# Last Toeplitz block of each half in the long-convolution stage as a single fp32 matmul for heads 4 to 63, with its weight buffer, semaphore and waits

A Trainium2 kernel in raw Bass, reviewed for correctness before it was run.

## The reference

~~~python
import numpy as np
import jax
import jax.numpy as jnp
def _softmax(x, axis=-1):
    return jax.nn.softmax(x, axis=axis)
def _gelu(x):
    return jax.nn.gelu(x, approximate=True)
def _silu(x):
    return jax.nn.silu(x)
def _sigmoid(x):
    return jax.nn.sigmoid(x)
def _layernorm(x, axis=-1, eps=1e-05):
    m = jnp.mean(x, axis=axis, keepdims=True)
    v = jnp.var(x, axis=axis, keepdims=True)
    return (x - m) / jnp.sqrt(v + eps)
def _scatter_add(tgt, idx, src, axis=0):
    return tgt.at[idx].add(src)
def _segment_sum(src, seg, n):
    return jax.ops.segment_sum(src, seg, n)
kernel_name = 'mk_cond_resid_d2_seqx_r4_750a0d'
def setup_inputs(seed: int=0):
    np.random.seed(seed)
    _w = jnp.asarray
    def _rec_inputs():
        import jax
        import jax.numpy as jnp
        _rk = jax.random.key(seed)
        x = -0.000125 + 0.9999 * jax.random.normal(jax.random.fold_in(_rk, 1), (128, 64, 1024), jnp.float32)
        _lenS = 64 - jax.random.randint(jax.random.fold_in(_rk, 7), (128,), 0, max(1, 64 // 4) + 1, jnp.int32)
        _lenS2 = 64 - jax.random.randint(jax.random.fold_in(_rk, 8), (128,), 0, max(1, 64 // 4) + 1, jnp.int32)
        itok_B_6_15 = jax.random.randint(jax.random.fold_in(_rk, 11), (128,), 6, 16, jnp.int32)
        itok_B_78_3631 = jax.random.randint(jax.random.fold_in(_rk, 12), (128,), 78, 908, jnp.int32)
        return (x, itok_B_6_15, itok_B_78_3631)
    x, itok_B_6_15, itok_B_78_3631 = _rec_inputs()
    def _L0_cond_setup():
        import jax, jax.numpy as jnp
        import numpy as np
        B, S, D_IN, D_OUT = (4, 512, 1024, 1024)
        RANK, MAX_LORAS = (16, 32)
        key = jax.random.key(seed)
        ks = jax.random.split(key, 6)
        x = jax.random.normal(ks[0], (B, S, D_IN), dtype=jnp.float32)
        adapter_ids = jax.random.randint(ks[1], (B,), 0, MAX_LORAS)
        base_weight = jax.random.normal(ks[2], (D_OUT, D_IN), dtype=jnp.float32) * D_IN ** (-0.5)
        base_bias = jax.random.normal(ks[3], (D_OUT,), dtype=jnp.float32) * 0.01
        lora_A_w = jax.random.normal(ks[4], (MAX_LORAS, RANK, D_IN), dtype=jnp.float32) * D_IN ** (-0.5)
        lora_B_w = jax.random.normal(ks[5], (MAX_LORAS, D_OUT, RANK), dtype=jnp.float32) * RANK ** (-0.5)
        return {'x': x, 'adapter_ids': adapter_ids, 'base_weight': base_weight, 'base_bias': base_bias, 'lora_A_w': lora_A_w, 'lora_B_w': lora_B_w}
    _L0_cond_all = _L0_cond_setup()
    _L0_cond_in = {k: v for k, v in _L0_cond_all.items() if k in ('base_weight', 'base_bias', 'lora_A_w', 'lora_B_w')}
    del _L0_cond_all
    def _L1_cond_setup():
        import math
        import jax, jax.numpy as jnp
        import numpy as np
        B, H, N, L = (16, 64, 64, 1024)
        DT_MIN, DT_MAX = (0.001, 0.1)
        def _get_kernel(log_dt, C, log_A_real, A_imag, length):
            dt = jnp.exp(log_dt)
            Cc = C[..., 0] + 1j * C[..., 1]
            A = -jnp.exp(log_A_real) + 1j * A_imag
            dtA = A * dt[:, None]
            Ct = Cc * (jnp.exp(dtA) - 1.0) / A
            P = dtA[:, :, None] * jnp.arange(length, dtype=jnp.float32)
            K = 2.0 * jnp.einsum('hn,hnl->hl', Ct, jnp.exp(P)).real
            return K
        key = jax.random.key(seed)
        ks = jax.random.split(key, 5)
        u = jax.random.normal(ks[0], (B, H, L), dtype=jnp.float32)
        log_dt = jax.random.uniform(ks[1], (H,), dtype=jnp.float32) * (math.log(DT_MAX) - math.log(DT_MIN)) + math.log(DT_MIN)
        C = jax.random.normal(ks[2], (H, N, 2), dtype=jnp.float32)
        log_A_real = jnp.log(0.5 * jnp.ones((H, N), dtype=jnp.float32))
        A_imag = math.pi * jnp.broadcast_to(jnp.arange(N, dtype=jnp.float32), (H, N))
        D = jax.random.normal(ks[3], (H,), dtype=jnp.float32)
        length = jax.random.randint(ks[4], (B,), 1, L + 1, dtype=jnp.int32)
        return {'u': u, 'log_dt': log_dt, 'C': C, 'log_A_real': log_A_real, 'A_imag': A_imag, 'D': D, 'length': length}
    _L1_cond_all = _L1_cond_setup()
    _L1_cond_in = {k: v for k, v in _L1_cond_all.items() if k in ('log_dt', 'C', 'log_A_real', 'A_imag', 'D')}
    del _L1_cond_all
    return {'x': x, 'itok_B_6_15': itok_B_6_15, 'itok_B_78_3631': itok_B_78_3631, 'L0_cond_base_weight': _L0_cond_in['base_weight'], 'L0_cond_base_bias': _L0_cond_in['base_bias'], 'L0_cond_lora_A_w': _L0_cond_in['lora_A_w'], 'L0_cond_lora_B_w': _L0_cond_in['lora_B_w'], 'L1_cond_log_dt': _L1_cond_in['log_dt'], 'L1_cond_C': _L1_cond_in['C'], 'L1_cond_log_A_real': _L1_cond_in['log_A_real'], 'L1_cond_A_imag': _L1_cond_in['A_imag'], 'L1_cond_D': _L1_cond_in['D']}
def reference(x, itok_B_6_15, itok_B_78_3631, L0_cond_base_weight, L0_cond_base_bias, L0_cond_lora_A_w, L0_cond_lora_B_w, L1_cond_log_dt, L1_cond_C, L1_cond_log_A_real, L1_cond_A_imag, L1_cond_D):
    import jax
    import jax.numpy as jnp
    def _L0_cond_ref(x, adapter_ids, base_weight, base_bias, lora_A_w, lora_B_w):
        import jax, jax.numpy as jnp
        import numpy as np
        B, S, D_IN, D_OUT = (4, 512, 1024, 1024)
        RANK, MAX_LORAS = (16, 32)
        result = jnp.einsum('bsd,od->bso', x, base_weight) + base_bias
        A = lora_A_w[adapter_ids]
        Bw = lora_B_w[adapter_ids]
        h = jnp.einsum('bsd,brd->bsr', x, A)
        lora_out = jnp.einsum('bsr,bor->bso', h, Bw)
        result = result + lora_out
        return result.astype(x.dtype)
    def _L1_cond_ref(u, log_dt, C, log_A_real, A_imag, D, length):
        import math
        import jax, jax.numpy as jnp
        import numpy as np
        B, H, N, L = (16, 64, 64, 1024)
        DT_MIN, DT_MAX = (0.001, 0.1)
        def _get_kernel(log_dt, C, log_A_real, A_imag, length):
            dt = jnp.exp(log_dt)
            Cc = C[..., 0] + 1j * C[..., 1]
            A = -jnp.exp(log_A_real) + 1j * A_imag
            dtA = A * dt[:, None]
            Ct = Cc * (jnp.exp(dtA) - 1.0) / A
            P = dtA[:, :, None] * jnp.arange(length, dtype=jnp.float32)
            K = 2.0 * jnp.einsum('hn,hnl->hl', Ct, jnp.exp(P)).real
            return K
        Bq, Hq, Lq = u.shape
        K = _get_kernel(log_dt, C, log_A_real, A_imag, Lq)
        n = 2 * Lq
        kf = jnp.fft.rfft(K, n=n)
        uf = jnp.fft.rfft(u, n=n)
        y = jnp.fft.irfft(uf * kf[None], n=n)[..., :Lq]
        y = y + u * D[:, None]
        mask = (jnp.arange(Lq)[None, :] < length[:, None]).astype(u.dtype)
        return y * mask[:, None, :]
    x = x + _L0_cond_ref(x, itok_B_6_15, L0_cond_base_weight, L0_cond_base_bias, L0_cond_lora_A_w, L0_cond_lora_B_w)
    x = x + _L1_cond_ref(x, L1_cond_log_dt, L1_cond_C, L1_cond_log_A_real, L1_cond_A_imag, L1_cond_D, itok_B_78_3631)
    return x
_drawn_inputs = setup_inputs
def setup_inputs(seed=0):
    import zlib
    import numpy as np
    out = dict(_drawn_inputs(seed))
    spreads = {'L1_cond_log_A_real': (-0.6931471824645996, 0.2)}
    factors = {'L0_cond_base_bias': 8.0}
    for name, (base, spread) in spreads.items():
        noise = np.random.default_rng([zlib.crc32(name.encode()), seed]).standard_normal(out[name].shape)
        drawn = base * np.exp(spread * noise) if base else spread * noise
        out[name] = jnp.asarray(drawn.astype(out[name].dtype))
    for name, factor in factors.items():
        out[name] = (out[name] * factor).astype(out[name].dtype)
    return out
~~~

## The kernel before

This version passed the check below.

Parts that the change does not touch are left out, as marked.

~~~python
import math
import concourse.bass as bass
from concourse import mybir
F32 = mybir.dt.float32
F32R = mybir.dt.float32r
BF16 = mybir.dt.bfloat16
I32 = mybir.dt.int32
ALU = mybir.AluOpType
ACT = mybir.ActivationFunctionType
P = 128
BANK = 512
TWO_PI_1 = 6.28125
TWO_PI_2 = math.floor((2 * math.pi - TWO_PI_1) * 2 ** 20) / 2 ** 20
TWO_PI_3 = 2 * math.pi - TWO_PI_1 - TWO_PI_2
LN2_1 = 0.693359375
LN2_2 = math.log(2) - LN2_1
ROUNDER = 1.5 * 2 ** 23
PI_BELOW = 3.1415925
def lora_s4d_kernel(nc, x_t, ids, lengths, w_t, bias_t, lora_a, lora_b, log_dt, c_re, c_im,
                    log_a_re, a_im, d_skip, out):
    n_groups = x_t.shape[0]
    NT = w_t.shape[0]
    L = NT * P
    n_adapters, rank, _ = lora_b.shape
    batch = ids.shape[1]
    G = batch // n_groups
    GH = G // 2
    heads = log_dt.shape[1]
    N = heads * G
    NH = N // 2
    R2 = GH * rank
    n_state = log_a_re.shape[0]
    assert 2 * R2 == P and N == BANK and 2 * n_state == P and L == 1024
    K_LOW = 32
    K_HIGH = L // K_LOW
    CH = 8
    n_chunks = heads // CH
    KPAD = P
    KROW = KPAD + L
    HQ = 4
    O_BANKS = 4
    x1_d = nc.dram_tensor("x1_scratch", [2 * n_groups, P, heads * NT * GH], F32, kind="Internal").ap()
    k_d = nc.dram_tensor("filter_scratch", [heads, KROW], F32, kind="Internal").ap()
    cursor = [((nc.sbuf_base + 63) // 64) * 64]
    def place(name, shape, dt, at=None):
        size = 2 if dt is BF16 else 4
        for n in shape[1:]:
            size *= n
        where = cursor[0] if at is None else at
        if at is None:
            cursor[0] = (where + size + 63) // 64 * 64
        assert where + size <= nc.sbuf_usable_end, (name, where + size)
        return nc.alloc_sbuf_tensor_at(name, shape, dt, offset=where)
    ids_sb = place("ids_sb", [1, batch], I32)
    bias_sb = place("bias_sb", [P, NT], F32)
    len_i = place("len_i", [P, batch], I32)
    len_f = place("len_f", [P, batch], F32)
    l_of = place("l_of", [P, NT], F32)
    mask = place("mask", [P, NT, batch], BF16)
    d_sb = place("d_sb", [1, heads], F32)
    zeros = place("zeros", [heads, KPAD], F32)
    kg_at = cursor[0]
    tiny_names = ["ldt", "lar", "aim", "cre", "cim", "dt", "ea", "xr", "yi", "th", "em1", "turns",
                  "red", "sn", "s2", "cm1", "cs", "nr", "ni", "inv", "t1", "t2", "qr", "qi", "ctr",
                  "cti", "p_cos", "p_sin"]
    tiny = {n: place("k_" + n, [P, heads], F32) for n in tiny_names}
    pow2_i = place("pow2_i", [P, heads], I32)
    low_k = place("low_k", [P, K_LOW], F32)
    high_k = place("high_k", [P, K_HIGH], F32)
    kg = {n: place("kg_" + n, [P, CH, K_LOW], F32)
          for n in ["ang", "arg_hi", "arg_lo", "turns", "sn", "s2", "cs", "mag_hi", "mag_lo",
                    "g", "f", "tmp"]}
    k_sb = place("k_sb", [K_HIGH, CH, K_LOW], F32)
    cursor[0] = max(cursor[0], kg_at + HQ * L * 4)
    w_at = cursor[0]
    w_hi = place("w_hi", [P, NT, NT, P], F32R)
    w_lo = place("w_lo", [P, NT, NT, P], F32R)
    x_raw_at = cursor[0]
    x_raw = [place(f"x_raw{i}", [P, NT, N], F32) for i in range(2)]
    x_split_at = cursor[0]
    x_hi = place("x_hi", [P, NT, N], F32R)
    x_lo = place("x_lo", [P, NT, N], F32R)
    x1_sb = place("x1_sb", [P, 2, heads, NT, GH], F32)
    a_raw = place("a_raw", [P, G, NT, rank], F32)
    a_st = place("a_st", [P, NT, 2, 2, R2], F32R)
    b_raw = place("b_raw", [R2, 2, NT, P], F32)
    b_st = place("b_st", [P, 2, NT, P], F32R)
    own = place("own", [R2, 2, heads, GH], BF16)
    h_low = place("h_low", [R2, N], F32)
    h_own = place("h_own", [R2, N], F32)
    hh = place("hh", [P, N], F32R)
    hl = place("hl", [P, N], F32R)
    W_RAW = 4
    w_raw = [place(f"w_raw{i}", [P, NT, P], F32, at=x_raw_at + NT * N * 4 + i * NT * P * 4)
             for i in range(W_RAW)]
    u_raw = [place(f"u_raw{i}", [P, 2 * n_groups, HQ, NT, GH], F32, at=x_raw_at + i * NT * N * 4) for i in range(2)]
    cursor[0] = w_at
    t_hi, t_lo, u_hi, u_lo = [], [], [], []
    for i in range(2):
        t_hi.append(place(f"t_hi{i}", [P, NT, P], F32R))
        t_lo.append(place(f"t_lo{i}", [P, NT, P], F32R))
        u_hi.append(place(f"u_hi{i}", [P, NT + 1, batch], F32R))
        u_lo.append(place(f"u_lo{i}", [P, NT + 1, batch], F32R))
        if i == 0:
            w_tiles_under_head0 = -(-(cursor[0] - w_at) // (NT * P * 4))
    t_raw = [place("t_raw0", [P, HQ, NT, P], F32, at=kg_at), place("t_raw1", [P, HQ, NT, P], F32)]
    assert cursor[0] <= x_raw_at
    cursor[0] = x_split_at
    OUT_BUFS = 3
    y_sb = [place(f"y_sb{i}", [P, NT, batch], F32) for i in range(2)]
    out_sb = [place(f"out_sb{i}", [P, NT, batch], F32) for i in range(OUT_BUFS)]
    acc = nc.alloc_psum_tensor("acc", [P, 8, BANK], F32)
    H_BANK = O_BANKS
    K_BANK = O_BANKS + 2
    sem = nc.alloc_semaphore
    ld_x = [sem(f"ld_x{i}") for i in range(2)]
    X0_PARTS = 4
    ld_x0 = [sem(f"ld_x0_{i}") for i in range(X0_PARTS)]
    W0_PARTS = 2
    ld_w0 = [sem(f"ld_w0_{i}") for i in range(W0_PARTS)]
    ld_w = [sem(f"ld_w{i}") for i in range(W_RAW)]
    ld_ids, ld_bias, ld_len, ld_k = sem("ld_ids"), sem("ld_bias"), sem("ld_len"), sem("ld_k")
    ld_a, ld_b = sem("ld_a"), sem("ld_b")
    ld_u = [sem(f"ld_u{i}") for i in range(2)]
    ld_t = [sem(f"ld_t{i}") for i in range(2)]
    st_x1, st_k, st_pad = sem("st_x1"), sem("st_k"), sem("st_pad")
    st_last = sem("st_last")
    st_out = [sem(f"st_out{i}") for i in range(OUT_BUFS)]
    c_whi, c_xhi, c_ahi, c_bhi, c_hhi, c_uhi, c_thi = (sem("c_" + n) for n in
                                                      ["whi", "xhi", "ahi", "bhi", "hhi", "uhi", "thi"])
    c_wlo, c_xlo, c_alo, c_blo, c_hlo, c_ulo, c_tlo = (sem("c_" + n) for n in
                                                      ["wlo", "xlo", "alo", "blo", "hlo", "ulo", "tlo"])
    c_last = sem("c_last")
    c_w0hi, c_w0lo = sem("c_w0hi"), sem("c_w0lo")
    c_hlow, c_uhi_early = sem("c_hlow"), sem("c_uhi_early")
    c_hown, c_x1, c_y, c_mask, c_zero = sem("c_hown"), sem("c_x1"), sem("c_y"), sem("c_mask"), sem("c_zero")
    p_iota, p_own, p_out = sem("p_iota"), sem("p_own"), sem("p_out")
    m_h, m_xfree, m_o, m_k, m_y = sem("m_h"), sem("m_xfree"), sem("m_o"), sem("m_k"), sem("m_y")
    f_args, f_funcs, f_factors, f_taken = sem("f_args"), sem("f_funcs"), sem("f_factors"), sem("f_taken")
    v_chain = sem("v_chain")
    def r32(ap):
        return ap.bitcast(F32)
    def reversed_cols(t):
        return t[:, :, ::-1]
    LAST = n_groups - 1
    def y_bank(h):
        return (O_BANKS + 2 * h) % 8
    def w_loaded(t):
        return 16 * (t // W_RAW + (t % W_RAW > 0))
    def a_part(half, part):
        return a_st[:, :, half, part, :].rearrange("p t (g r) -> p g t r", r=rank)
    def u_part(parts, h, g0, g1):
        return parts[h % 2][:, 1:, g0 * G:g1 * G].rearrange("p t (g b) -> p t g b", b=GH)
    def u_source(h, g0, g1):
        return u_raw[h // HQ % 2][:, 2 * g0:2 * g1, h % HQ, :, :].rearrange("p g t b -> p t g b")
    def x1_source(h):
        return x1_sb[:, :, h, :, :].rearrange("p a t b -> p t a b")
    def u_loaded(q):
        return 16 * (q // 2 + 1 + (q % 2 == 0))
    def products(hi_lo_weights, hi_lo_moving):
        (whi, wlo), (mhi, mlo) = hi_lo_weights, hi_lo_moving
        return [(whi, mhi), (whi, mlo), (wlo, mhi)]
    FUNCS_PRE, FUNCS_CHUNK = 3, 6
    with nc.Block() as block:
        @block.sync
        def _(sp):
            def load_x(g):
                sp.dma_start(x_raw[g % 2][:, :, :].rearrange("p t n -> p (t n)"), x_t[g]).then_inc(ld_x[g % 2], 16)
            def load_x0(part):
                w = NT // X0_PARTS
                sp.dma_start(x_raw[0][:, part * w:(part + 1) * w, :].rearrange("p t n -> p (t n)"),
                             x_t[0, :, part * w * N:(part + 1) * w * N]).then_inc(ld_x0[part], 16)
            def adapter_of(g, i):
                b = g * G + i
                row = sp.value_load(ids_sb[0:1, b:b + 1], min_val=0, max_val=n_adapters - 1)
                return bass.DynSlice(row, 1)
            def load_a(g, i, row):
                sp.dma_start(a_raw[:, i, :, :].rearrange("p t r -> p (t r)"),
                             lora_a[row, :, :].rearrange("a p n -> (a p) n")).then_inc(ld_a, 16)
            def load_b(g, i, row):
                half, j = divmod(i, GH)
                sp.dma_start(b_raw[j * rank:(j + 1) * rank, half, :, :].rearrange("p t n -> p (t n)"),
                             lora_b[row, :, :].rearrange("a r n -> (a r) n")).then_inc(ld_b, 16)
            def load_adapters(g):
                sp.wait_ge(c_alo, 2 * g)
                sp.wait_ge(c_blo, g)
                for i in range(G):
                    row = adapter_of(g, i)
                    load_a(g, i, row)
                    load_b(g, i, row)
            def load_w(t):
                if t >= W_RAW:
                    if t == W_RAW:
                        sp.wait_ge(c_w0lo, W0_PARTS)
                    else:
                        sp.wait_ge(c_wlo, t - W_RAW)
                sp.dma_start(w_raw[t % W_RAW][:, :, :].rearrange("p t n -> p (t n)"), w_t[t])\
                  .then_inc(ld_w[t % W_RAW], 16)
            def load_t(q):
                if q >= 2:
                    sp.wait_ge(c_tlo, HQ * (q - 1))
                src = bass.AP(k_d.tensor, q * HQ * KROW + KPAD - (P - 1), [[1, P], [KROW, HQ], [1, L]])
                sp.dma_start(t_raw[q % 2][:, :, :, :].rearrange("p h t n -> p h (t n)"), src).then_inc(ld_t[q % 2], 16)
            def load_u(q, g0=0, g1=n_groups):
                if q >= 2:
                    sp.wait_ge(p_out, HQ * (q - 1))
                w = HQ * NT * GH
                sp.dma_start(u_raw[q % 2][:, 2 * g0:2 * g1, :, :, :].rearrange("p g h t b -> p g (h t b)"),
                             x1_d[2 * g0:2 * g1, :, q * w:(q + 1) * w].rearrange("g p w -> p g w")).then_inc(ld_u[q % 2], 16)
            for part in range(X0_PARTS):
                if part < W0_PARTS:
                    w = NT // W0_PARTS
                    sp.dma_start(w_raw[0][:, part * w:(part + 1) * w, :].rearrange("p t n -> p (t n)"),
                                 w_t[0, :, part * w * P:(part + 1) * w * P]).then_inc(ld_w0[part], 16)
                load_x0(part)
                if part == 0:
                    sp.dma_start(ids_sb[:, :], ids).then_inc(ld_ids, 16)
            sp.wait_ge(ld_ids, 16)
            load_w(1)
            rows = [adapter_of(0, i) for i in range(G)]
            for i, row in enumerate(rows):
                load_a(0, i, row)
            load_w(2)
            for i, row in enumerate(rows):
                load_b(0, i, row)
            for t in range(3, W_RAW):
                load_w(t)
            sp.dma_start(bias_sb[:, :], bias_t).then_inc(ld_bias, 16)
            sp.dma_start(tiny["ldt"][:, :], bass.AP(log_dt.tensor, 0, [[0, P], [1, heads]])).then_inc(ld_k, 16)
            for half in range(2):
                part = slice(half * n_state, (half + 1) * n_state)
                for n, src in (("lar", log_a_re), ("aim", a_im), ("cre", c_re), ("cim", c_im)):
                    sp.dma_start(tiny[n][part, :], src).then_inc(ld_k, 16)
            sp.dma_start(d_sb[:, :], d_skip).then_inc(ld_k, 16)
            sp.dma_start(len_i[:, :], bass.AP(lengths.tensor, 0, [[0, P], [1, batch]])).then_inc(ld_len, 16)
            for t in range(W_RAW, NT):
                load_w(t)
            sp.wait_ge(c_zero, 1)
            sp.dma_start(k_d[:, 0:KPAD], zeros[:, :]).then_inc(st_pad, 16)
            sp.wait_ge(c_wlo, NT - 1)
            load_x(1)
            for g in range(n_groups):
                if g + 1 < n_groups:
                    load_adapters(g + 1)
                if 2 <= g < 2 + n_chunks:
                    c = g - 2
                    sp.wait_ge(f_taken, c + 1)
                    dst = bass.AP(k_d.tensor, c * CH * KROW + KPAD, [[K_LOW, K_HIGH], [KROW, CH], [1, K_LOW]])
                    sp.dma_start(dst, k_sb[:, :, :]).then_inc(st_k, 16)
                if g == n_groups - 1:
                    sp.wait_ge(c_x1, NT * g)
                    sp.wait_ge(st_x1, 16 * g)
                    load_u(0, 0, g)
                    sp.wait_ge(st_k, 16 * n_chunks)
                    sp.wait_ge(st_pad, 16)
                    load_t(0)
                sp.wait_ge(c_x1, NT * (g + 1))
                sp.dma_start(x1_d[2 * g:2 * g + 2].rearrange("a p w -> p a w"),
                             x1_sb[:, :, :, :, :].rearrange("p a h t b -> p a (h t b)")).then_inc(st_x1, 16)
                if g + 2 < n_groups:
                    load_x(g + 2)
            sp.wait_ge(m_o, NT * n_groups)
            load_t(1)
            sp.wait_ge(st_x1, 16 * n_groups)
            load_u(0, n_groups - 1, n_groups)
            load_u(1)
            for h in range(heads - 1):
                sp.wait_ge(p_out, h + 1)
                sp.dma_start(out[h], out_sb[h % OUT_BUFS][:, :, :].rearrange("p t b -> p (t b)"))\
                  .then_inc(st_out[h % OUT_BUFS], 16)
                q, r = divmod(h, HQ)
                if r == HQ - 1 and q + 2 < heads // HQ:
                    load_u(q + 2)
                    load_t(q + 2)
            for half in range(2):
                tiles = slice(half * NT // 2, (half + 1) * NT // 2)
                sp.wait_ge(c_last, half + 1)
                sp.dma_start(out[heads - 1, :, tiles.start * batch:tiles.stop * batch],
                             out_sb[(heads - 1) % OUT_BUFS][:, tiles, :].rearrange("p t b -> p (t b)"))\
                  .then_inc(st_last, 16)
# ... lines 281 to 284 left out
        def _(act):
            def copy(dst, src):
                return act.activation(dst, src, ACT.Copy)
            def split_w0(part):
                act.wait_ge(ld_w0[part], 16)
                ks = slice(part * NT // W0_PARTS, (part + 1) * NT // W0_PARTS)
                copy(w_hi[:, 0, ks, :], w_raw[0][:, ks, :]).then_inc(c_w0hi, 1)
            def split_w(t):
                act.wait_ge(ld_w[t % W_RAW], w_loaded(t))
                copy(w_hi[:, t, :, :], w_raw[t % W_RAW][:, :, :]).then_inc(c_whi, 1)
            def split_x(g, t):
                if g == 0:
# ... lines 297 to 299 left out
                if g > 0:
                    act.wait_ge(m_xfree, NT * (g - 1) + t + 1)
                copy(x_hi[:, t, :], x_raw[g % 2][:, t, :]).then_inc(c_xhi, 1)
            def split_a(g):
                act.wait_ge(ld_a, 16 * G * (g + 1))
                if g > 0:
                    act.wait_ge(m_h, g)
                for half in range(2):
                    copy(a_part(half, 0), a_raw[:, half * GH:(half + 1) * GH, :, :]).then_inc(c_ahi, 1)
            def split_b(g):
                act.wait_ge(ld_b, 16 * G * (g + 1))
                if g > 0:
                    act.wait_ge(m_o, NT * g)
                copy(b_st[0:R2, :, :, :], b_raw[:, :, :, :]).then_inc(c_bhi, 1)
            def split_h(g):
                act.wait_ge(m_h, g + 1)
                copy(h_low[:, :], acc[R2:P, H_BANK + g % 2, :]).then_inc(c_hlow, 1)
                act.wait_ge(c_hown, g + 1)
                if g > 0:
                    act.wait_ge(m_o, NT * g)
                for rows in (slice(0, R2), slice(R2, P)):
                    copy(hh[rows, :], h_own[:, :]).then_inc(c_hhi, 1)
            def filter_pre():
                act.wait_ge(ld_k, 16 * 10)
                act.wait_ge(f_args, 1)
                act.activation(tiny["th"][:, :], tiny["xr"][:, :], ACT.Tanh, scale=0.5).then_inc(f_funcs, 1)
                act.wait_ge(f_args, 2)
                act.activation(tiny["sn"][:, :], tiny["red"][:, :], ACT.Sin).then_inc(f_funcs, 1)
                act.activation(tiny["s2"][:, :], tiny["red"][:, :], ACT.Sin, scale=0.5).then_inc(f_funcs, 1)
            def filter_chunk(c):
                act.wait_ge(f_args, 2 + 3 * c + 1)
                act.activation(kg["mag_hi"][:, :, :], kg["arg_hi"][:, :, :], ACT.Exp).then_inc(f_funcs, 1)
                act.activation(kg["mag_lo"][:, :, :], kg["arg_lo"][:, :, :], ACT.Exp).then_inc(f_funcs, 1)
                for i in range(2):
                    act.wait_ge(f_args, 2 + 3 * c + 2 + i)
                    act.activation(kg["sn"][:, :, :], kg["ang"][:, :, :], ACT.Sin).then_inc(f_funcs, 1)
                    act.activation(kg["s2"][:, :, :], kg["ang"][:, :, :], ACT.Sin, scale=0.5).then_inc(f_funcs, 1)
            for part in range(W0_PARTS):
                split_w0(part)
                for t in range(part * NT // 4, (part + 1) * NT // 4):
                    split_x(0, t)
            for t in range(W0_PARTS * NT // 4, NT):
                split_x(0, t)
            split_w(1)
            split_a(0)
            split_w(2)
            split_b(0)
            split_h(0)
            for t in range(3, NT):
                split_w(t)
            for g in range(n_groups):
                if g == 0:
                    filter_pre()
                if 1 <= g <= n_chunks:
                    filter_chunk(g - 1)
                if g + 1 < n_groups:
                    split_a(g + 1)
                    for t in range(NT):
                        split_x(g + 1, t)
                    split_b(g + 1)
                    split_h(g + 1)
            def free_parts(h):
                if h == 0:
                    act.wait_ge(m_o, NT * (n_groups - 1) + w_tiles_under_head0)
                elif h == 1:
                    act.wait_ge(m_o, NT * n_groups)
                else:
                    act.wait_ge(m_y, h - 1)
            def split_t(h):
                q, r = divmod(h, HQ)
                act.wait_ge(ld_t[q % 2], 16 * (q // 2 + 1))
                copy(t_hi[h % 2][:, :, :], reversed_cols(t_raw[q % 2][:, r, :, :])).then_inc(c_thi, 1)
            def split_u_early(h):
                act.wait_ge(ld_u[0], 16)
                copy(u_part(u_hi, h, 0, LAST), u_source(h, 0, LAST)).then_inc(c_uhi_early, 1)
            def split_u(h):
                q, r = divmod(h, HQ)
                if q == 0:
                    act.wait_ge(c_x1, NT * n_groups)
                    copy(u_part(u_hi, h, LAST, n_groups), x1_source(h)).then_inc(c_uhi, 1)
                else:
                    act.wait_ge(ld_u[q % 2], u_loaded(q))
                    copy(u_part(u_hi, h, 0, n_groups), u_source(h, 0, n_groups)).then_inc(c_uhi, 1)
            for h in range(heads):
                free_parts(h)
                split_t(h)
                if h < HQ:
                    split_u_early(h)
                split_u(h)
        @block.vector
        def _(dve):
            links = [0]
            def link(ins):
                links[0] += 1
                ins.then_inc(v_chain, 1)
                dve.wait_ge(v_chain, links[0])
            def minus_hi(dst, src, hi):
                return dve.tensor_tensor(dst, src, r32(hi), ALU.subtract)
            def split_w0(part):
                dve.wait_ge(c_w0hi, part + 1)
                ks = slice(part * NT // W0_PARTS, (part + 1) * NT // W0_PARTS)
                minus_hi(w_lo[:, 0, ks, :], w_raw[0][:, ks, :], w_hi[:, 0, ks, :]).then_inc(c_w0lo, 1)
            def split_w(t):
                dve.wait_ge(c_whi, t)
                minus_hi(w_lo[:, t, :, :], w_raw[t % W_RAW][:, :, :], w_hi[:, t, :, :]).then_inc(c_wlo, 1)
            def split_x(g, t):
                dve.wait_ge(c_xhi, NT * g + t + 1)
                minus_hi(x_lo[:, t, :], x_raw[g % 2][:, t, :], x_hi[:, t, :]).then_inc(c_xlo, 1)
            def split_a(g):
                for half in range(2):
                    dve.wait_ge(c_ahi, 2 * g + half + 1)
                    minus_hi(a_part(half, 1), a_raw[:, half * GH:(half + 1) * GH, :, :],
                             a_part(half, 0)).then_inc(c_alo, 1)
            def split_b(g):
                dve.wait_ge(c_bhi, g + 1)
                minus_hi(b_st[R2:P, :, :, :], b_raw[:, :, :, :], b_st[0:R2, :, :, :]).then_inc(c_blo, 1)
            def keep_own(g):
                if g == 0:
                    dve.wait_ge(p_own, 3)
                dve.wait_ge(c_hlow, g + 1)
                link(dve.tensor_tensor(h_low[:, :], acc[0:R2, H_BANK + g % 2, :], h_low[:, :], ALU.add))
                dve.tensor_tensor(h_own[:, :], h_low[:, :], own[:, :, :, :].rearrange("p a h b -> p (a h b)"),
                                  ALU.mult).then_inc(c_hown, 1)
            def split_h(g):
                dve.wait_ge(c_hhi, 2 * g + 1)
                for rows in (slice(0, R2), slice(R2, P)):
                    minus_hi(hl[rows, :], h_own[:, :], hh[0:R2, :]).then_inc(c_hlo, 1)
            def make_x1(g, t):
                if g == 0 and t == 0:
                    dve.wait_ge(ld_bias, 16)
                if g > 0 and t == 0:
                    dve.wait_ge(st_x1, 16 * g)
                dve.wait_ge(m_o, NT * g + t + 1)
                dve.scalar_tensor_tensor(
                    out=x1_sb[:, :, :, t, :].rearrange("p a h b -> p (a h) b"),
                    in0=acc[:, (NT * g + t) % O_BANKS, :].rearrange("p (c b) -> p c b", b=GH),
                    scalar=bias_sb[:, t:t + 1],
                    in1=x_raw[g % 2][:, t, :].rearrange("p (c b) -> p c b", b=GH),
                    op0=ALU.add, op1=ALU.add).then_inc(c_x1, 1)
            def make_mask():
                dve.wait_ge(ld_len, 16)
# ... lines 441 to 554 left out
            def filter_evac(c):
# ... lines 556 to 558 left out
                link(dve.tensor_copy(k_sb[:, :, :].rearrange("a h b -> a (h b)"),
                                     acc[0:K_HIGH, K_BANK + c % 2, 0:CH * K_LOW]))
                first = k_sb[0:1, :, 0:1].rearrange("a h b -> a (h b)")
                dve.tensor_tensor(first, first, d_sb[0:1, c * CH:(c + 1) * CH], ALU.add).then_inc(f_taken, 1)
            def split_t(h):
                q, r = divmod(h, HQ)
                dve.wait_ge(c_thi, h + 1)
                minus_hi(t_lo[h % 2][:, :, :], reversed_cols(t_raw[q % 2][:, r, :, :]),
                         t_hi[h % 2][:, :, :]).then_inc(c_tlo, 1)
            def split_u_early(h):
# ... lines 569 to 571 left out
            def split_u(h):
                dve.wait_ge(c_uhi, h + 1)
                g0, src = (LAST, x1_source(h)) if h < HQ else (0, u_source(h, 0, n_groups))
                minus_hi(u_part(u_lo, h, g0, n_groups), src, u_part(u_hi, h, g0, n_groups)).then_inc(c_ulo, 1)
            dve.memset(zeros[:, :], 0.0).then_inc(c_zero, 1)
# ... lines 577 to 590 left out
            for g in range(n_groups):
# ... lines 592 to 601 left out
                for t in range(2, NT - 2):
                    make_x1(g, t)
                    if g == 0 and t == 3:
                        filter_factors()
                if g < LAST:
# ... lines 607 to 628 left out
            def finish_half(half):
# ... lines 630 to 638 left out
                dve.tensor_tensor(out_sb[h % OUT_BUFS][:, tiles, :].rearrange("p t (g b) -> p t g b", b=GH),
                                  y.rearrange("p t (g b) -> p t g b", b=GH),
                                  u_source(h, 0, n_groups)[:, tiles, :, :], ALU.add).then_inc(c_last, 1)
            for h in range(heads):
                if h == 1:
# ... lines 644 to 646 left out
                if h >= 1:
                    split_t(h)
                    if h < HQ:
                        split_u_early(h)
                split_u(h)
# ... lines 652 to 656 left out
        def _(pool):
# ... lines 658 to 669 left out
            for h in range(heads - 1):
                q, r = divmod(h, HQ)
                pool.wait_ge(c_y, h + 1)
                if r == 0:
# ... lines 674 to 678 left out
                                   y_sb[h % 2][:, :, :].rearrange(view, b=GH),
                                   u_source(h, 0, n_groups), ALU.add).then_inc(p_out, 1)
        @block.tensor
        def _(pe):
            def adapters_down(g):
                pe.wait_ge(c_alo, 2 * (g + 1))
                for half in range(2):
                    cols = slice(half * NH, (half + 1) * NH)
                    for t in range(NT):
                        for i, m in enumerate((x_hi, x_lo)):
                            mm = pe.matmul(acc[:, H_BANK + g % 2, cols],
                                           a_st[:, t, half, :, :].rearrange("p k r -> p (k r)"), m[:, t, cols],
                                           start=t == 0 and i == 0, stop=t == NT - 1 and i == 1)
                mm.then_inc(m_h, 1)
            def base(g, t):
                n = NT * g + t
                if n >= O_BANKS:
                    pe.wait_ge(c_x1, n - O_BANKS + 1)
                if g == 0 and t > 0:
                    pe.wait_ge(c_wlo, t)
                for k in range(NT):
                    if g == 0 and t == 0 and k % (NT // W0_PARTS) == 0:
                        pe.wait_ge(c_w0lo, k * W0_PARTS // NT + 1)
                    if t == 0:
                        pe.wait_ge(c_xlo, NT * g + k + 1)
                    pairs = products((w_hi[:, t, k, :], w_lo[:, t, k, :]), (x_hi[:, k, :], x_lo[:, k, :]))
                    for i, (w, m) in enumerate(pairs):
                        mm = pe.matmul(acc[:, n % O_BANKS, :], w, m, start=k == 0 and i == 0, stop=False)
                    if t == NT - 1:
                        mm.then_inc(m_xfree, 1)
            def adapters_up(g, t):
                if t == 0:
                    pe.wait_ge(c_blo, g + 1)
                    pe.wait_ge(c_hlo, 2 * (g + 1))
                    pe.wait_ge(c_hhi, 2 * (g + 1))
                for half in range(2):
                    cols = slice(half * NH, (half + 1) * NH)
                    for i, m in enumerate((hh, hl)):
                        mm = pe.matmul(acc[:, (NT * g + t) % O_BANKS, cols], b_st[:, half, t, :], m[:, cols],
                                       start=False, stop=half == 1 and i == 1)
                mm.then_inc(m_o, 1)
            def filters(c):
                pe.wait_ge(f_factors, c + 1)
                if c >= 2:
                    pe.wait_ge(f_taken, c - 1)
                for h in range(CH):
                    mm = pe.matmul(acc[0:K_HIGH, K_BANK + c % 2, h * K_LOW:(h + 1) * K_LOW],
                                   kg["g"][:, h, :], kg["f"][:, h, :], start=True, stop=True)
                mm.then_inc(m_k, 1)
            for g in range(n_groups):
                lag = 2 if g == 0 else 1
                for t in range(lag):
                    base(g, t)
                adapters_down(g)
                for t in range(lag, NT):
                    base(g, t)
                    adapters_up(g, t - lag)
                    if t == NT - 2 and 1 <= g <= n_chunks:
                        filters(g - 1)
                for t in range(NT - lag, NT):
                    adapters_up(g, t)
            HALF = NT // 2
            for h in range(heads):
                if h < 2:
                    pe.wait_ge(c_zero, 1 + 2 * (h + 1))
                if h == 2:
                    pe.wait_ge(c_x1, NT * n_groups)
                pe.wait_ge(c_tlo, h + 1)
                pe.wait_ge(c_ulo, h + 1 + min(h + 1, HQ))
                if h >= 4:
                    pe.wait_ge(c_y, h - 3)
                for half in range(2):
                    bank = acc[:, y_bank(h) + half, :]
                    blocks = range(HALF * (half + 1))
                    for d in blocks:
                        first = max(d, HALF * half)
                        end = HALF * (half + 1)
                        if end - first == 1:
                            first -= 1
                        src = slice(first - d + 1, end - d + 1)
                        cols = slice((first - HALF * half) * batch, (end - HALF * half) * batch)
                        t_pair = (t_hi[h % 2][:, d, :], t_lo[h % 2][:, d, :])
                        u_pair = (u_hi[h % 2][:, src, :], u_lo[h % 2][:, src, :])
                        for i, (w, m) in enumerate(products(t_pair, u_pair)):
                            mm = pe.matmul(bank[:, cols], w, m.rearrange("p t b -> p (t b)"),
                                           start=d == 0 and i == 0, stop=d == blocks[-1] and i == 2)
                    if half == 1 or h == heads - 1:
                        mm.then_inc(m_y, 1)
def kernel(x, itok_B_6_15, itok_B_78_3631, L0_cond_base_weight, L0_cond_base_bias, L0_cond_lora_A_w,
           L0_cond_lora_B_w, L1_cond_log_dt, L1_cond_C, L1_cond_log_A_real, L1_cond_A_imag, L1_cond_D):
    import numpy as np
    import concourse.bacc as bacc
    from concourse.bass_utils import run_bass_kernel_spmd
    x = np.asarray(x)
    batch, heads, width = x.shape
    n_adapters, rank, _ = np.shape(L0_cond_lora_A_w)
    nt = width // P
    g = P // rank
    xs = x.reshape(batch // g, 2, g // 2, heads, nt, P)[..., ::-1]
    w = np.asarray(L0_cond_base_weight).reshape(nt, P, nt, P)[:, ::-1, :, ::-1]
    la = np.asarray(L0_cond_lora_A_w).reshape(n_adapters, rank, nt, P)[..., ::-1]
    lb = np.asarray(L0_cond_lora_B_w).reshape(n_adapters, nt, P, rank)[:, :, ::-1]
    c = np.asarray(L1_cond_C)
    arrays = {
        "x_t": xs.transpose(0, 5, 4, 1, 3, 2).reshape(batch // g, P, -1),
        "ids": np.asarray(itok_B_6_15).reshape(1, -1),
        "lengths": np.asarray(itok_B_78_3631).reshape(1, -1),
        "w_t": w.transpose(0, 3, 2, 1).reshape(nt, P, -1),
        "bias_t": np.asarray(L0_cond_base_bias).reshape(nt, P)[:, ::-1].T,
        "lora_a": la.transpose(0, 3, 2, 1).reshape(n_adapters, P, -1),
        "lora_b": lb.transpose(0, 3, 1, 2).reshape(n_adapters, rank, -1),
        "log_dt": np.asarray(L1_cond_log_dt).reshape(1, -1),
        "c_re": c[..., 0].T,
        "c_im": c[..., 1].T,
        "log_a_re": np.asarray(L1_cond_log_A_real).T,
        "a_im": np.asarray(L1_cond_A_imag).T,
        "d_skip": np.asarray(L1_cond_D).reshape(1, -1),
    }
    arrays = {n: np.ascontiguousarray(a) for n, a in arrays.items()}
    nc = bacc.Bacc("TRN2", target_bir_lowering=False, num_devices=1)
    aps = [nc.dram_tensor(n, a.shape, mybir.dt.from_np(a.dtype), kind="ExternalInput").ap()
           for n, a in arrays.items()]
    out = nc.dram_tensor("out", [heads, P, nt * batch], F32, kind="ExternalOutput").ap()
    lora_s4d_kernel(nc, *aps, out)
    result = run_bass_kernel_spmd(nc, [arrays], core_ids=[0]).results[0]["out"]
    result = result.reshape(heads, P, nt, batch)[:, ::-1].transpose(3, 0, 2, 1)
    return np.ascontiguousarray(result.reshape(batch, heads, width))
~~~

## The change

In the convolution stage, the last diagonal block of each half feeds only one 128-column tile. The old code widened it to two tiles with a zero pad and ran three split fp32r products. For heads from `HQ` on, the change replaces those three with one plain fp32 matmul over 128 columns. It takes the moving operand straight from `u_raw` and the weights from a small reversed fp32 copy, `t_full`, which ScalarE writes beside `t_hi`. A new semaphore, `c_tfull`, tells the PE when the copy is ready and keeps `t_raw` from being reloaded too early.

~~~diff
--- before.py
+++ after.py
@@ -106,8 +106,9 @@
     t_raw = [place("t_raw0", [P, HQ, NT, P], F32, at=kg_at), place("t_raw1", [P, HQ, NT, P], F32)]
     assert cursor[0] <= x_raw_at
     cursor[0] = x_split_at
     OUT_BUFS = 3
+    t_full = [place(f"t_full{i}", [P, 2, P], F32) for i in range(2)]
     y_sb = [place(f"y_sb{i}", [P, NT, batch], F32) for i in range(2)]
     out_sb = [place(f"out_sb{i}", [P, NT, batch], F32) for i in range(OUT_BUFS)]
     acc = nc.alloc_psum_tensor("acc", [P, 8, BANK], F32)
     H_BANK = O_BANKS
@@ -129,9 +130,9 @@
     c_whi, c_xhi, c_ahi, c_bhi, c_hhi, c_uhi, c_thi = (sem("c_" + n) for n in
                                                       ["whi", "xhi", "ahi", "bhi", "hhi", "uhi", "thi"])
     c_wlo, c_xlo, c_alo, c_blo, c_hlo, c_ulo, c_tlo = (sem("c_" + n) for n in
                                                       ["wlo", "xlo", "alo", "blo", "hlo", "ulo", "tlo"])
-    c_last = sem("c_last")
+    c_last, c_tfull = sem("c_last"), sem("c_tfull")
     c_w0hi, c_w0lo = sem("c_w0hi"), sem("c_w0lo")
     c_hlow, c_uhi_early = sem("c_hlow"), sem("c_uhi_early")
     c_hown, c_x1, c_y, c_mask, c_zero = sem("c_hown"), sem("c_x1"), sem("c_y"), sem("c_mask"), sem("c_zero")
     p_iota, p_own, p_out = sem("p_iota"), sem("p_own"), sem("p_out")
@@ -198,8 +199,10 @@
                   .then_inc(ld_w[t % W_RAW], 16)
             def load_t(q):
                 if q >= 2:
                     sp.wait_ge(c_tlo, HQ * (q - 1))
+                    if q >= 3:
+                        sp.wait_ge(c_tfull, HQ * (q - 2))
                 src = bass.AP(k_d.tensor, q * HQ * KROW + KPAD - (P - 1), [[1, P], [KROW, HQ], [1, L]])
                 sp.dma_start(t_raw[q % 2][:, :, :, :].rearrange("p h t n -> p h (t n)"), src).then_inc(ld_t[q % 2], 16)
             def load_u(q, g0=0, g1=n_groups):
                 if q >= 2:
@@ -368,8 +371,11 @@
             def split_t(h):
                 q, r = divmod(h, HQ)
                 act.wait_ge(ld_t[q % 2], 16 * (q // 2 + 1))
                 copy(t_hi[h % 2][:, :, :], reversed_cols(t_raw[q % 2][:, r, :, :])).then_inc(c_thi, 1)
+                if h >= HQ:
+                    copy(t_full[h % 2][:, :, :],
+                         reversed_cols(t_raw[q % 2][:, r, NT // 2 - 1::NT // 2, :])).then_inc(c_tfull, 1)
             def split_u_early(h):
                 act.wait_ge(ld_u[0], 16)
                 copy(u_part(u_hi, h, 0, LAST), u_source(h, 0, LAST)).then_inc(c_uhi_early, 1)
             def split_u(h):
@@ -743,8 +749,10 @@
                     pe.wait_ge(c_zero, 1 + 2 * (h + 1))
                 if h == 2:
                     pe.wait_ge(c_x1, NT * n_groups)
                 pe.wait_ge(c_tlo, h + 1)
+                if h >= HQ:
+                    pe.wait_ge(c_tfull, h - HQ + 1)
                 pe.wait_ge(c_ulo, h + 1 + min(h + 1, HQ))
                 if h >= 4:
                     pe.wait_ge(c_y, h - 3)
                 for half in range(2):
@@ -752,17 +760,22 @@
                     blocks = range(HALF * (half + 1))
                     for d in blocks:
                         first = max(d, HALF * half)
                         end = HALF * (half + 1)
+                        last = d == blocks[-1]
+                        if end - first == 1 and h >= HQ:
+                            mm = pe.matmul(bank[:, (HALF - 1) * batch:], t_full[h % 2][:, half, :],
+                                           u_raw[h // HQ % 2][:, :, h % HQ, 0, :], start=False, stop=last)
+                            continue
                         if end - first == 1:
                             first -= 1
                         src = slice(first - d + 1, end - d + 1)
                         cols = slice((first - HALF * half) * batch, (end - HALF * half) * batch)
                         t_pair = (t_hi[h % 2][:, d, :], t_lo[h % 2][:, d, :])
                         u_pair = (u_hi[h % 2][:, src, :], u_lo[h % 2][:, src, :])
                         for i, (w, m) in enumerate(products(t_pair, u_pair)):
                             mm = pe.matmul(bank[:, cols], w, m.rearrange("p t b -> p (t b)"),
-                                           start=d == 0 and i == 0, stop=d == blocks[-1] and i == 2)
+                                           start=d == 0 and i == 0, stop=last and i == 2)
                     if half == 1 or h == heads - 1:
                         mm.then_inc(m_y, 1)
 def kernel(x, itok_B_6_15, itok_B_78_3631, L0_cond_base_weight, L0_cond_base_bias, L0_cond_lora_A_w,
            L0_cond_lora_B_w, L1_cond_log_dt, L1_cond_C, L1_cond_log_A_real, L1_cond_A_imag, L1_cond_D):
~~~

## The check

The check is the build for the chip, then a run in the instruction-level simulator with its race detector on. The run must end, and the outputs must be finite and agree with the reference within bounds. The ways it can end:

A. it passes
B. a data race: two accesses to the same memory (SBUF, PSUM or DRAM) that nothing orders, a PSUM bank conflict among them
C. a semaphore race: a wait that different increments can meet, or an increment or clear that is not ordered with a wait and can change what the wait sees
D. deadlock or hang: instructions wait on each other for ever, whether the build finds the cycle, the simulator stops, or the run times out
E. NaN or inf turns up in an output or on the way
F. wrong values: finite, but they differ from the reference by more than the check allows
G. a read of memory that was never written or still holds another tile's data, or an access out of bounds
H. the build refuses the kernel: no space, an operand or instruction that the hardware rules do not allow, or a check of the builder such as low-precision accumulation
I. the chip stops the program with an error

## The review, before the run

Sizes: `NT`=8, `HALF`=4, `HQ`=4, `batch`=128, `n_groups`=16, `GH`=4, 64 heads.

**Indices.** `end - first == 1` holds at d=3 for half 0 and at d=7 for half 1. `NT // 2 - 1::NT // 2` picks tiles 3 and 7, so `t_full[:, half, :]` is the right block, reversed as `t_hi` is. The old code used `src = slice(0, 2)`: the zero pad, then tile 0 into output tile 3 of the bank. The new code sends `u_raw[..., h % HQ, 0, :]` (tile 0) to columns 384 to 512. Its [32, 4] order is the (g b) order of `u_part`, so the values match.

**PSUM.** The d=0 matmul covers all 512 columns with `start`, in both halves. `start=False` therefore accumulates on written columns, consistent with the Trainium skill's "PSUM — Partial Sum Buffer". `mm` is assigned before `continue`, and the new matmul is the last of each half, so `m_y` fires on the true last instruction. Its counts are unchanged, two for head 63 included. `y_bank` and the `c_y` wait are untouched.

**`t_full` reuse.** ACT writes slot h%2 after `act.wait_ge(m_y, h - 1)`, so head h-2 is finished on the PE. The PE waits `c_tfull >= h - HQ + 1`: 1 at head 4, 60 at head 63. ACT increments it exactly 60 times.

**`t_raw` reuse.** `load_t(q)` overwrites quad q-2. For q=2 that is quad 0, which has no `t_full` copies. For q>=3 it needs the copies of heads 4 to 4(q-1)-1, which is 4(q-2), the value waited on. The call follows `p_out >= 4(q-1)`, so those heads are already done and no cycle arises.

**`u_raw` as a PE operand.** Arrival: ACT waits `ld_u` at `u_loaded(q)`, then `c_uhi`, then DVE `c_ulo`, then the PE's existing wait. Quad 0 arrives in parts, but heads 0 to 3 do not take the new path. Reload: `load_u(q)` waits `p_out >= HQ*(q-1)`. That follows `c_y` and `m_y` of the last head of quad q-2, so the PE's read is over.

**Space.** `t_full` takes 2048 bytes at `x_split_at`, where `x_hi[:, 0, :]` lived. It pushes `y_sb` and `out_sb` up by 2048 bytes. The total is 2048 + 8192 + 12288 = 22528, inside the 32768 bytes of `x_hi` plus `x_lo`, so `x1_sb` is not reached. `out_sb[1]` now straddles the two old buffers. It is written only after `c_y`, after all group-phase matmuls. ACT first writes `t_full` at head 4 after `m_y >= 3`, which also follows them.

**Uninitialised reads.** `t_full` is fully written (2 × 128 columns), and quads 1 and up of `u_raw` load in full.

**Semaphores.** `c_tfull` has one incrementing engine, is never cleared, and adds one to about 70 of the 256 the chip has.

**Numerics.** Both operands are F32, as in `filters`. Full fp32 replaces a three-product split, so accuracy should not worsen. Mixing fp32r and fp32 matmuls in one group still sums into fp32 PSUM.

**Least trusted place.** The new matmul pairs a 2-D output `bank[:, (HALF - 1) * batch:]` with a 3-D strided moving operand [128, 32, 4]. Every other visible matmul passes 2-D operands, and the old one flattened with `rearrange`. These dims cannot be merged, since the stride is 128 elements over runs of 4. The free counts agree (128 each), and partition comes from dim 0 alone. Only a strict shape-equality check in the builder would refuse it. A smaller doubt is the positive-step slice `3::4`, which must count two elements; ordinary slice arithmetic does.

Chances: A 82%, B 4%, C 1%, D 1%, E 1%, F 3%, G 1%, H 6%, I 1%.

Forecast: A.

## The result

The version passed the check.

## An earlier try

An earlier version of this change was refused by the build:

~~~text
AssertionError: matmul: the stationary operand (lhsT) lowers to [[4096, 128], [-1, 128]], whose free dimension has a negative step; the compiler back end reads the stationary operand back to front, so lhsT cannot be reversed (the compiler back end: "RHS AP cannot have negative stride")
  line 809, in kernel: lora_s4d_kernel(nc, *aps, out)
  line 682, in lora_s4d_kernel: @block.tensor
  line 760, in _: mm = pe.matmul(bank[:, (NT // 2 - 1) * batch:], t_raw[q % 2][:, r, d, ::-1],
~~~

From that version to this one:

~~~diff
--- before.py
+++ after.py
@@ -101,18 +101,19 @@
         t_lo.append(place(f"t_lo{i}", [P, NT, P], F32R))
         u_hi.append(place(f"u_hi{i}", [P, NT + 1, batch], F32R))
         u_lo.append(place(f"u_lo{i}", [P, NT + 1, batch], F32R))
         if i == 0:
             w_tiles_under_head0 = -(-(cursor[0] - w_at) // (NT * P * 4))
     t_raw = [place("t_raw0", [P, HQ, NT, P], F32, at=kg_at), place("t_raw1", [P, HQ, NT, P], F32)]
     assert cursor[0] <= x_raw_at
     cursor[0] = x_split_at
     OUT_BUFS = 3
+    t_full = [place(f"t_full{i}", [P, 2, P], F32) for i in range(2)]
     y_sb = [place(f"y_sb{i}", [P, NT, batch], F32) for i in range(2)]
     out_sb = [place(f"out_sb{i}", [P, NT, batch], F32) for i in range(OUT_BUFS)]
     acc = nc.alloc_psum_tensor("acc", [P, 8, BANK], F32)
     H_BANK = O_BANKS
     K_BANK = O_BANKS + 2
     sem = nc.alloc_semaphore
     ld_x = [sem(f"ld_x{i}") for i in range(2)]
     X0_PARTS = 4
     ld_x0 = [sem(f"ld_x0_{i}") for i in range(X0_PARTS)]
@@ -124,19 +125,19 @@
     ld_u = [sem(f"ld_u{i}") for i in range(2)]
     ld_t = [sem(f"ld_t{i}") for i in range(2)]
     st_x1, st_k, st_pad = sem("st_x1"), sem("st_k"), sem("st_pad")
     st_last = sem("st_last")
     st_out = [sem(f"st_out{i}") for i in range(OUT_BUFS)]
     c_whi, c_xhi, c_ahi, c_bhi, c_hhi, c_uhi, c_thi = (sem("c_" + n) for n in
                                                       ["whi", "xhi", "ahi", "bhi", "hhi", "uhi", "thi"])
     c_wlo, c_xlo, c_alo, c_blo, c_hlo, c_ulo, c_tlo = (sem("c_" + n) for n in
                                                       ["wlo", "xlo", "alo", "blo", "hlo", "ulo", "tlo"])
-    c_last = sem("c_last")
+    c_last, c_tfull = sem("c_last"), sem("c_tfull")
     c_w0hi, c_w0lo = sem("c_w0hi"), sem("c_w0lo")
     c_hlow, c_uhi_early = sem("c_hlow"), sem("c_uhi_early")
     c_hown, c_x1, c_y, c_mask, c_zero = sem("c_hown"), sem("c_x1"), sem("c_y"), sem("c_mask"), sem("c_zero")
     p_iota, p_own, p_out = sem("p_iota"), sem("p_own"), sem("p_out")
     m_h, m_xfree, m_o, m_k, m_y = sem("m_h"), sem("m_xfree"), sem("m_o"), sem("m_k"), sem("m_y")
     f_args, f_funcs, f_factors, f_taken = sem("f_args"), sem("f_funcs"), sem("f_factors"), sem("f_taken")
     v_chain = sem("v_chain")
     def r32(ap):
         return ap.bitcast(F32)
@@ -193,19 +194,20 @@
                     if t == W_RAW:
                         sp.wait_ge(c_w0lo, W0_PARTS)
                     else:
                         sp.wait_ge(c_wlo, t - W_RAW)
                 sp.dma_start(w_raw[t % W_RAW][:, :, :].rearrange("p t n -> p (t n)"), w_t[t])\
                   .then_inc(ld_w[t % W_RAW], 16)
             def load_t(q):
                 if q >= 2:
                     sp.wait_ge(c_tlo, HQ * (q - 1))
-                    sp.wait_ge(m_y, HQ * (q - 1))
+                    if q >= 3:
+                        sp.wait_ge(c_tfull, HQ * (q - 2))
                 src = bass.AP(k_d.tensor, q * HQ * KROW + KPAD - (P - 1), [[1, P], [KROW, HQ], [1, L]])
                 sp.dma_start(t_raw[q % 2][:, :, :, :].rearrange("p h t n -> p h (t n)"), src).then_inc(ld_t[q % 2], 16)
             def load_u(q, g0=0, g1=n_groups):
                 if q >= 2:
                     sp.wait_ge(p_out, HQ * (q - 1))
                 w = HQ * NT * GH
                 sp.dma_start(u_raw[q % 2][:, 2 * g0:2 * g1, :, :, :].rearrange("p g h t b -> p g (h t b)"),
                              x1_d[2 * g0:2 * g1, :, q * w:(q + 1) * w].rearrange("g p w -> p g w")).then_inc(ld_u[q % 2], 16)
             for part in range(X0_PARTS):
@@ -364,18 +366,21 @@
                     act.wait_ge(m_o, NT * (n_groups - 1) + w_tiles_under_head0)
                 elif h == 1:
                     act.wait_ge(m_o, NT * n_groups)
                 else:
                     act.wait_ge(m_y, h - 1)
             def split_t(h):
                 q, r = divmod(h, HQ)
                 act.wait_ge(ld_t[q % 2], 16 * (q // 2 + 1))
                 copy(t_hi[h % 2][:, :, :], reversed_cols(t_raw[q % 2][:, r, :, :])).then_inc(c_thi, 1)
+                if h >= HQ:
+                    copy(t_full[h % 2][:, :, :],
+                         reversed_cols(t_raw[q % 2][:, r, NT // 2 - 1::NT // 2, :])).then_inc(c_tfull, 1)
             def split_u_early(h):
                 act.wait_ge(ld_u[0], 16)
                 copy(u_part(u_hi, h, 0, LAST), u_source(h, 0, LAST)).then_inc(c_uhi_early, 1)
             def split_u(h):
                 q, r = divmod(h, HQ)
                 if q == 0:
                     act.wait_ge(c_x1, NT * n_groups)
                     copy(u_part(u_hi, h, LAST, n_groups), x1_source(h)).then_inc(c_uhi, 1)
                 else:
@@ -739,32 +744,33 @@
                 for t in range(NT - lag, NT):
                     adapters_up(g, t)
             HALF = NT // 2
             for h in range(heads):
                 if h < 2:
                     pe.wait_ge(c_zero, 1 + 2 * (h + 1))
                 if h == 2:
                     pe.wait_ge(c_x1, NT * n_groups)
                 pe.wait_ge(c_tlo, h + 1)
+                if h >= HQ:
+                    pe.wait_ge(c_tfull, h - HQ + 1)
                 pe.wait_ge(c_ulo, h + 1 + min(h + 1, HQ))
                 if h >= 4:
                     pe.wait_ge(c_y, h - 3)
                 for half in range(2):
                     bank = acc[:, y_bank(h) + half, :]
                     blocks = range(HALF * (half + 1))
                     for d in blocks:
                         first = max(d, HALF * half)
                         end = HALF * (half + 1)
                         last = d == blocks[-1]
                         if end - first == 1 and h >= HQ:
-                            q, r = divmod(h, HQ)
-                            mm = pe.matmul(bank[:, (NT // 2 - 1) * batch:], t_raw[q % 2][:, r, d, ::-1],
-                                           u_raw[q % 2][:, :, r, 0, :], start=False, stop=last)
+                            mm = pe.matmul(bank[:, (HALF - 1) * batch:], t_full[h % 2][:, half, :],
+                                           u_raw[h // HQ % 2][:, :, h % HQ, 0, :], start=False, stop=last)
                             continue
                         if end - first == 1:
                             first -= 1
                         src = slice(first - d + 1, end - d + 1)
                         cols = slice((first - HALF * half) * batch, (end - HALF * half) * batch)
                         t_pair = (t_hi[h % 2][:, d, :], t_lo[h % 2][:, d, :])
                         u_pair = (u_hi[h % 2][:, src, :], u_lo[h % 2][:, src, :])
                         for i, (w, m) in enumerate(products(t_pair, u_pair)):
                             mm = pe.matmul(bank[:, cols], w, m.rearrange("p t b -> p (t b)"),
~~~

## Which parts matter

Each of these was run through the same check:

- the change without its part at lines 202 to 202 (from `src = bass.AP(k_d.tensor, q * HQ * KROW + KPAD - (P - 1), [[1, P], [KR`) of the kernel before: passed the check
- the change without its part at lines 756 to 764 (from `if end - first == 1:`) of the kernel before: passed the check

## Why

**Weights.** The earlier try used `t_raw[q % 2][:, r, d, ::-1]` as the stationary operand. The build refused it, because the stationary operand may not have a negative step. This version moves the reversal into the ScalarE copy that fills `t_full`, so the matmul's `t_full[h % 2][:, half, :]` has a positive step. The slice `NT // 2 - 1::NT // 2` gives tiles 3 and 7, which are the d of the last block in half 0 and half 1.

**Moving operand.** `u_raw[h // HQ % 2][:, :, h % HQ, 0, :]` is [128, 32, 4], with a step of 128 elements over runs of 4. It meets a 2-D output of 128 columns, and the build took it. Tile 0 is the tile that the old `src = slice(0, 2)` placed in the second of its two column blocks. The first block received only the zero pad. Columns 384 to 512 of the bank therefore get the same term.

**Accumulation.** At d=0 `first` is `HALF * half`, so the first matmul has `start` and covers all 512 columns. The new `start=False` then adds. Keeping the old two-tile product in place of the new matmul also passed, so both forms are within the bounds. No run separates their errors.

**`t_full` reuse.** ACT waits `act.wait_ge(m_y, h - 1)`, so head h-2, the slot's last user, has finished. The PE waits `h - HQ + 1`, which runs from 1 to 60 against 60 increments. Without that wait the order would rest on ACT's queue order, since the copy is issued before head h's `c_uhi`. That was not run.

**`t_raw` reload.** `c_tlo` alone does not cover the new reader: DVE waits only for `c_thi`, and the `t_full` copy comes after it. The added `sp.wait_ge(c_tfull, HQ * (q - 2))` states the order directly, yet the version without it passed. The reason is the loop that calls `load_t(q)`: SP has already waited for `p_out` at HQ*(q-1). By the visible lines Pool gets there through `c_y`. The PE waits for `c_tfull` up to HQ*(q-2) before it finishes that quad's last head. The step from `m_y` to `c_y` is in lines left out. The wait is a second guard. It would carry the order if `load_t` were called earlier.

**`u_raw` reload.** The PE is a new reader here. Arrival reaches it through `ld_u`, `c_uhi`, `c_ulo`. The reload waits for `p_out`, which follows the PE's work on the head. A reload gated on `c_ulo` would have let the DMA overwrite what the PE reads (not run). Quad 0 arrives in two parts, and `h >= HQ` keeps it off this path.

**Space.** The buffers from `x_split_at` now take 22528 bytes, inside the 32768 of `x_hi` and `x_lo`. The group matmuls precede the first `m_y` on the PE, and the first `t_full` copy waits for `m_y` of 3.

**Not settled.** The evidence gives no speed for either version and no output error. It does not show whether the PE's own `c_tfull` wait is needed.

## On a chip

The pass leaves open how fast the plain fp32 matmul runs among fp32r ones, and how their sums round together on silicon; nothing shown settles either. The moving operand's runs of four fp32 values fill 16 bytes, and the Trainium skill's "SBUF — State Buffer" gives that as the line size, so the stride should cost little. That is an inference, not a measurement.

## The review in hindsight

The forecast was right. The deciding steps were the reuse counts: `m_y >= h - 1` before the `t_full` write, 60 increments against a last wait of 60, and `p_out` before either reload.

The review also found that the call "follows `p_out >= 4(q-1)`, so those heads are already done", but used it only to rule out a cycle. The same sentence shows that the new `c_tfull` wait in `load_t` is already implied, and the run without that line bears this out.

One real gap is in the operand rules. The review put its doubt on the moving operand's three dimensions, which the build accepted. On the order in which the stationary operand is read, it said that the block is "reversed as `t_hi` is", which is right, and did not name the operand's step. The rule the earlier try met is that a stationary operand may not be read backwards. The `reversed_cols` inside the ScalarE copy is what satisfies it, and the review never named that.

## What to carry to other kernels

When a matmul is to read a buffer directly instead of a prepared copy, check the stationary operand's steps: the build shown here refuses a negative one in the free dimension, and in this kernel the reversal went into a ScalarE copy. Then list every reload of each buffer that gained a reader, and find the wait that follows the new reader's last access. A wait may already be implied by a longer chain. Follow that chain before calling its absence a race, as the run without the `load_t` wait shows.
